# A change to a kernel

A Trainium2 kernel in Tile for eight cores. Each change is traced through the code before it is run; then its result is given, and at the end why.

## The inputs

From the reference program:

~~~python
kernel_name = 'mk_seq_preln_d1_jaxref_r8_8492e7'
~~~

The reference program's inputs, by name, type and shape, before any split over the cores:

~~~text
L0_attn_x: bfloat16 [2, 1024, 128]
L0_attn_h_filter: bfloat16 [4, 128]
L0_attn_g_filter: bfloat16 [4, 128]
L0_attn_h_synth: bfloat16 [4, 128]
L0_attn_g_synth: bfloat16 [4, 128]
L0_attn_norm_gamma: bfloat16 [128]
L0_attn_norm_beta: bfloat16 [128]
L0_ffn_gate_w: bfloat16 [16, 128]
L0_ffn_up_w: bfloat16 [16, 512, 128]
L0_ffn_up_b: bfloat16 [16, 512]
L0_ffn_gw: bfloat16 [16, 512, 128]
L0_ffn_gb: bfloat16 [16, 512]
L0_ffn_down_w: bfloat16 [16, 128, 512]
L0_ffn_down_b: bfloat16 [16, 128]
L0_ffn_sh_gate_w: bfloat16 [256, 128]
L0_ffn_sh_up_w: bfloat16 [256, 128]
L0_ffn_sh_down_w: bfloat16 [128, 256]
~~~

## The kernel

This version passes the check below. Parts that the changes do not touch are left out, as marked.

~~~python
import concourse.bass as bass
from concourse import mybir
F32 = mybir.dt.float32
F16 = mybir.dt.float16
BF16 = mybir.dt.bfloat16
I32 = mybir.dt.int32
ALU = mybir.AluOpType
ACT = mybir.ActivationFunctionType
G8 = [list(range(8))]
LN_EPS = 1e-5
ATT_EPS = 1e-6
CAP = 256
WARM = dict(wa=8, wb=0, wd=1, we=1, wf=2, wg=2, wi=6, wk=4, wl=1, ws0=1, ws1=5, ws2=4, wq=3, wp=3)
NPASS = 3
BIG = 4096
def input_shard_spec():
    e8 = ("core_a", "core_b", "hbm")
    return {
        "L0_attn_x": ("core_a", None, None),
        "L0_ffn_gate_w": (e8, None),
        "L0_ffn_up_w": (e8, None, None),
        "L0_ffn_up_b": (e8, None),
        "L0_ffn_gw": (e8, None, None),
        "L0_ffn_gb": (e8, None),
        "L0_ffn_down_w": (e8, None, None),
        "L0_ffn_down_b": (e8, None),
    }
def kernel(tc, ins, outs):
    nc = tc.nc
    with tc.manual_schedule():
        _body(tc, nc, ins, outs[0])
def _body(tc, nc, ins, out):
    V, S, P, T = nc.vector, nc.scalar, nc.gpsimd, nc.tensor
    x = ins["L0_attn_x"]
    ds = bass.ds
    with (
        tc.sbuf_pool(name="cst", bufs=1) as cp,
        tc.sbuf_pool(name="wrk", bufs=1) as wp,
        tc.psum_pool(name="ps", bufs=1) as pp,
    ):
        def ct(shape, dt, name):
            return cp.tile(shape, dt, name=name)
        def wt(shape, dt, name):
            return wp.tile(shape, dt, name=name)
        def ps1(shape, name, dt=F32):
            return pp.tile(shape, dt, name=name, tag="one", bufs=4)
        x2 = x[0, :, :]
        xt = ct([128, 4, 2, 128], BF16, "xt")
        xh = ct([64, 4, 128], BF16, "xh")
        V.memset(xh[:], 0.0)
        dz = ct([128, 512], BF16, "dz")
        V.memset(dz[:], 0.0)
        def warm(key, full):
            n = full.shape[-1]
            for i in range(WARM.get(key, 0)):
                T.matmul(full, lhsT=dz[:, 0:128], rhs=dz[:, 0:n], start=True, stop=True)
        wat = ps1([128, 512], "wat")
        warm("wa", wat[:])
        nc.sync.dma_start(out=xt[:], in_=x2.rearrange("(q p j) c -> p q j c", q=4, j=2))
        nc.sync.dma_start(out=xh[0:8, 1:4, :], in_=x2[0:768, :].rearrange("(q r) c -> r q c", r=256)[248:256])
# ... lines 61 to 69 left out
        uw = ct([128, 2, 4, 128], BF16, "uw")
        gw = ct([128, 2, 4, 128], BF16, "gw")
        dw = ct([128, 2, 512], BF16, "dw")
        nc.sync.dma_start(out=gw[:], in_=ins["L0_ffn_gw"][:, :, :].rearrange("e (t f) d -> f e t d", f=128))
        nc.sync.dma_start(out=uw[:], in_=ins["L0_ffn_up_w"][:, :, :].rearrange("e (t f) d -> f e t d", f=128))
        nc.sync.dma_start(out=dw[:], in_=ins["L0_ffn_down_w"][:, :, :].rearrange("e d f -> d e f"))
        gwr = ct([2, 128], BF16, "gwr")
        nc.sync.dma_start(out=gwr[:], in_=ins["L0_ffn_gate_w"][:, :])
        gam = ct([128, 128], BF16, "gam")
        bet = ct([128, 128], BF16, "bet")
        nc.sync.dma_start(out=bet[:], in_=ins["L0_attn_norm_beta"][:].partition_broadcast(128))
        nc.sync.dma_start(out=gam[:], in_=ins["L0_attn_norm_gamma"][:].partition_broadcast(128))
        brow = ct([16, 128], BF16, "brow")
        nc.sync.dma_start(out=brow[0:8, :], in_=ins["L0_ffn_gb"][:, :].rearrange("e (t f) -> (e t) f", f=128))
        nc.sync.dma_start(out=brow[8:16, :], in_=ins["L0_ffn_up_b"][:, :].rearrange("e (t f) -> (e t) f", f=128))
        shg = ct([128, 2, 128], BF16, "shg")
        shu = ct([128, 2, 128], BF16, "shu")
# ... lines 87 to 89 left out
        nc.sync.dma_start(out=shd[:], in_=ins["L0_ffn_sh_down_w"][:, :])
        def iota(shape, pattern, name, dt=F32, base=0, cm=0):
            t_ = ct(shape, dt, name)
            P.iota(t_[:], pattern=pattern, base=base, channel_multiplier=cm, allow_small_or_imprecise_dtypes=True)
            return t_
        irow = iota([128, 128], [[1, 128]], "irow")
        pcol = iota([128, 1], [[0, 1]], "pcol", cm=1)
        pi = iota([128, 2], [[0, 2]], "pi", dt=I32, cm=1)
# ... lines 98 to 102 left out
        pid = nc.partition_id()
# ... lines 104 to 106 left out
        idb = ct([128, 128], BF16, "idb")
        V.tensor_scalar(out=idb[:], in0=irow[:], scalar1=pcol[:], scalar2=None, op0=ALU.is_equal)
        V.tensor_scalar(out=idh[:], in0=irow[:], scalar1=pcol[:], scalar2=None, op0=ALU.is_equal)
        pi8 = ct([128, 2], I32, "pi8")
        V.tensor_scalar(out=pi8[:, 0:1], in0=pi[:, 0:1], scalar1=3, scalar2=None, op0=ALU.logical_shift_right)
        V.tensor_scalar(out=pi8[:, 1:2], in0=pi[:, 0:1], scalar1=63, scalar2=None, op0=ALU.bitwise_and)
# ... lines 113 to 130 left out
        mv1 = wt([128, 3, 2], F32, "mv1")
        V.memset(mv1[:], 0.0)
        kvc = wt([128, 10], F32, "kvc")
        V.memset(kvc[:, 9:10], 0.0)
        P.memset(db[:], 0.0)
        nc.sync.dma_start(out=db[0:1, :], in_=ins["L0_ffn_down_b"][:, :].rearrange("e d -> (e d)").unsqueeze(0))
        hTa = ct([128, 8, 256], F16, "hTa")
        hNa = ct([128, 8, 256], F16, "hNa")
        eoa = [ct([128, 8, 128], F16, "eoa%d" % i) for i in range(4)]
        posd = nc.dram_tensor("posd", [8, 4, 128], F16, kind="Internal")
        posd = posd[:, :, :]
        fall = ct([128, 8, 2, 128], BF16, "fall")
        kva = ct([128, 8, 10], F32, "kva")
        xo = xt[:, ds(q, 1), :, :].rearrange("p a j c -> p (a j) c")
        xhq = xh[:, ds(q, 1), :].rearrange("p a c -> p (a c)")
        mkw = ct([128, 136], F32, "mkw")
        P.tensor_copy(mkw[:], msk1[:, ds(q * 128, 136)])
        mk2 = ct([128, 67], F32, "mk2")
        P.tensor_copy(mk2[:], msk3[:, ds(q * 64, 67)])
        st1 = wt([128, 3, 6], F32, "st1")
        for j in range(2):
# ... lines 152 to 156 left out
        V.bn_stats(out=st1[0:64, 2, :], in_=xhq)
        V.bn_aggr(out=mv1[0:64, 2, :], in_=st1[0:64, 2, :])
# ... lines 159 to 163 left out
        D = ct([128, 18, 128], F16, "D")
# ... lines 165 to 175 left out
        P.tensor_scalar(out=D[:, 3, :], in0=idh[:], scalar1=fT[:, 3:4], scalar2=None, op0=ALU.mult)
        V.tensor_scalar(out=xnh[:], in0=xhq, scalar1=mv1[0:64, 2, 0:1], scalar2=rs1[0:64, 2:3], op0=ALU.subtract, op1=ALU.mult)
# ... lines 178 to 186 left out
        DH = [D[:, k, :] for k in range(4)]
        DG = [D[:, 4 + k, :] for k in range(4)]
        DHS = [D[:, 8 + k, :] for k in range(5)]
        DGS = [D[:, 13 + k, :] for k in range(5)]
# ... lines 191 to 197 left out
        V.tensor_tensor(out=fS[:, :, 3:5], in0=f2[:, :, 0:3:2], in1=f2[:, :, 1:4:2], op=ALU.add)
        V.tensor_tensor(out=fS[:, :, 1:2], in0=f2[:, :, 1:2], in1=f2[:, :, 2:3], op=ALU.add)
        V.tensor_copy(fS[:, :, 0:3:2], f2[:, :, 0:4:3])
        l1s = wt([128, 136], F16, "l1s")
        V.tensor_tensor(out=l1s[:], in0=l1p, in1=mkw[:], op=ALU.mult)
# ... lines 203 to 215 left out
        warm("wf", kvf[:])
        def mkD(i, eng):
            if eng is S:
                S.mul(D[:, 8 + i, :], idh[:], fS[:, i // 5, i % 5:i % 5 + 1])
            else:
                V.tensor_scalar(out=D[:, 8 + i, :], in0=idh[:], scalar1=fS[:, i // 5, i % 5:i % 5 + 1], scalar2=None, op0=ALU.mult)
# ... lines 222 to 225 left out
        S.activation(reN[:], ltN, ACT.Relu)
        S.copy(vN[:, 0:128], ltN)
        qN = wt([64, 128], F16, "qN")
        V.scalar_tensor_tensor(out=qN[:], in0=exN[:], scalar=1.0, in1=reN[:], op0=ALU.min, op1=ALU.add)
        bmask = ct([128, 128], F32, "bmask")
        V.tensor_scalar(out=bmask[:], in0=i8[:].rearrange("p a b -> p (a b)"), scalar1=pf8[:, 0:1],
                        scalar2=1.0 / 256, op0=ALU.is_equal, op1=ALU.mult)
        T.matmul(kvp, lhsT=qN[:], rhs=vN[:, 0:129], start=True, stop=True)
        kvb = wt([128, 128], F32, "kvb")
        V.tensor_tensor(out=kvb[:], in0=kvp[:, 0:128], in1=bmask[:], op=ALU.mult)
        S.copy(kvc[:, 8:9], kvp[:, 128:129])
        V.tensor_reduce(out=kvc[:, 0:8], in_=kvb[:].rearrange("p (a b) -> p b a", b=8), axis=mybir.AxisListType.X, op=ALU.add)
        with (
            tc.collective(replica_groups=G8, shared_outs=[kva[:], hTa[:], hNa[:], eoa[0][:], eoa[1][:], eoa[2][:], eoa[3][:], posd, fall[:]], sems=11) as cc,
        ):
            s_kv, s_hT, s_hN, s_pos, s_e0, s_e1, s_e2, s_e3, s_f0, s_f1, s_f2 = cc.sems
            s_eo = (s_e0, s_e1, s_e2, s_e3)
            cc.remote_dma_broadcast_einops(kva[:], kvc[:], remote_sem=s_kv, repeat="R p f -> S p R f")
            xob = wt([128, 2, 128], F32, "xob")
            P.tensor_tensor(out=xob[:], in0=xo, in1=bet[:].unsqueeze(1).broadcast_to([128, 2, 128]), op=ALU.add)
            zx = ct([128, 4, 9], F16, "zx")
            P.memset(zx[:], 0.0)
# ... lines 248 to 254 left out
            itab = ct([128, 256], F16, "itab")
            P.iota(itab[:], pattern=[[1, 256]], base=0, channel_multiplier=0, allow_small_or_imprecise_dtypes=True)
            itab2 = ct([128, 256, 2], F16, "itab2")
            P.iota(itab2[:], pattern=[[1, 256], [0, 2]], base=0, channel_multiplier=0, allow_small_or_imprecise_dtypes=True)
            itab4 = ct([128, 256, 4], F16, "itab4")
            P.iota(itab4[:], pattern=[[1, 256], [0, 4]], base=0, channel_multiplier=0, allow_small_or_imprecise_dtypes=True)
            with tc.psum_pool(name="pw", bufs=1) as pw:
                gps = pw.tile([128, 18], BF16, name="gps", tag="w", bufs=2)
                h1p = ps1([128, 130], "h1p")
                for k in range(4):
                    T.matmul(h1p[:], lhsT=DG[k], rhs=xnT[:, ds(5 + k, 130, 2)], start=(k == 0), stop=(k == 3))
                h2p = ps1([128, 67], "h2p")
                for k in range(4):
                    T.matmul(h2p[:], lhsT=DG[k], rhs=l1s[:, ds(k, 67, 2)], start=(k == 0), stop=(k == 3))
                T.transpose(gps[:, 0:2], gwr[:], idb[0:2, 0:2])
                T.transpose(gps[:, 2:18], brow[:], idb[0:16, 0:16])
                lwf = [ps1([128, 512], "lw%d" % i) for i in range(2)]
                lw = [f_[:, 0:65] for f_ in lwf]
                reT = wt([128, 67], F32, "reT")
                V.tensor_scalar(out=reT[:], in0=ltT[:], scalar1=0.0, scalar2=None, op0=ALU.max)
                exT = wt([128, 67], F32, "exT")
                S.activation(exT[:], ltT[:], ACT.Exp)
                wN = ct([128, 2], F16, "wN")
                V.tensor_copy(wN[:], gps[:, 0:2])
                wsq = wt([128, 2], F16, "wsq")
                V.tensor_tensor(out=wsq[:], in0=wN[:], in1=wN[:], op=ALU.mult)
                nps = ps1([128, 1], "nps")
                for e in range(2):
                    T.matmul(nps[:], lhsT=wsq[:, e:e + 1].broadcast_to([128, 128]), rhs=onesh[:, 0:1], start=(e == 0), stop=(e == 1))
                bnd = wt([128, 1], F32, "bnd")
                warm("wg", lwf[0][:])
                qT = wt([128, 67], F16, "qT")
                V.scalar_tensor_tensor(out=qT[:], in0=exT[:], scalar=1.0, in1=reT[:], op0=ALU.min, op1=ALU.add)
# ... lines 288 to 292 left out
                V.tensor_tensor(out=h1s[:], in0=h1p[:], in1=mkw[:, 2:132], op=ALU.mult)
                gwT = ct([128, 2, 512], BF16, "gwT")
                uwT = ct([128, 2, 512], BF16, "uwT")
                dwT = ct([128, 2, 512], BF16, "dwT")
                shT = ct([128, 512], BF16, "shT")
                shdT = ct([128, 256], BF16, "shdT")
                def wtrans(dst, srcs, name):
                    pt_ = pw.tile([128, 512], BF16, name=name, tag="w", bufs=2)
                    for i, s_ in enumerate(srcs):
                        T.transpose(pt_[:, 128 * i:128 * i + 128], s_, idb[:])
                    S.copy(dst, pt_[:, 0:128 * len(srcs)])
                S.activation(bnd[:], nps[:], ACT.Ln, scale=128 * 1.05, bias=epst[:, 1:2])
                S.activation(bnd[:], bnd[:], ACT.Exp, scale=0.5)
                gsb = ct([128, 18], F32, "gsb")
                V.tensor_copy(gsb[:], gps[:])
                cc.wait_inc(s_kv, 16, acquire=[kva[:]])
                kvs = wt([128, 9], F32, "kvs")
                V.tensor_reduce(out=kvs[:], in_=kva[:, ds(b4 * 4, 4), 0:9].rearrange("p r f -> p f r"), axis=mybir.AxisListType.X, op=ALU.add)
                zm = wt([128, 128], F16, "zm")
                V.tensor_scalar(out=zm[:], in0=bmask[:], scalar1=kvs[:, 8:9], scalar2=None, op0=ALU.mult)
                kvm = wt([128, 128], F16, "kvm")
                V.scalar_tensor_tensor(out=kvm[:].rearrange("p (a b) -> p a b", b=8), in0=bmask[:].rearrange("p (a b) -> p a b", b=8), scalar=256.0,
                                       in1=kvs[:, 0:8].unsqueeze(1).broadcast_to([128, 16, 8]), op0=ALU.mult, op1=ALU.mult)
                lo = [pw.tile([128, 128], F32, name="lo%d" % i, tag="lo%d" % i, bufs=1) for i in range(2)]
                taps1 = (((3, 0), (4, 1)), ((0, 0), (1, 1), (2, 2)))
                for par in range(2):
                    for i, (c, o) in enumerate(taps1[par]):
                        T.matmul(lw[par], lhsT=DGS[c], rhs=h2s[:, o:o + 65], start=(i == 0), stop=False)
                den = ps1([128, 67], "den")
                num = ps1([128, 67], "num")
                T.matmul(den[:], lhsT=zm[:], rhs=qT[:], start=True, stop=True)
# ... lines 324 to 327 left out
                for par in range(2):
                    T.matmul(lo[par][:], lhsT=xnT[:, ds(8 + par, 128, 2)], rhs=idh[:], start=True, stop=False)
                    for c, o in taps0[par]:
                        T.matmul(lo[par][:], lhsT=h1s[:, o:o + 128], rhs=DGS[c], start=False, stop=False)
# ... lines 332 to 335 left out
                S.preload_act_table_set("abs_reciprocal_sqrt_and_small")
                wtrans(shT[:], [shg[:, 0, :], shg[:, 1, :], shu[:, 0, :], shu[:, 1, :]], "shp")
                V.tensor_tensor(out=at[:], in0=num[:], in1=rd[:], op=ALU.mult)
                wtrans(shdT[:], [shd[:, 0:128], shd[:, 128:256]], "shdp")
                W0 = lambda: wtrans(gwT[:, 0, :], [gw[:, 0, t, :] for t in range(4)], "gwp0")
                W1 = lambda: wtrans(uwT[:, 0, :], [uw[:, 0, t, :] for t in range(4)], "uwp0")
                W2 = lambda: wtrans(gwT[:, 1, :], [gw[:, 1, t, :] for t in range(4)], "gwp1")
                l1w = wt([128, 130], F16, "l1w")
                for par in range(2):
                    n_ = len(taps1[par])
                    for i, (c, o) in enumerate(taps1[par]):
                        T.matmul(lw[par], lhsT=DHS[c], rhs=at[:, o:o + 65], start=False, stop=(i == n_ - 1))
                    V.tensor_tensor(out=l1w[:].rearrange("c (i s) -> c s i", s=2)[:, par, :], in0=lw[par],
# ... lines 349 to 361 left out
                h16 = wt([128, 256], F16, "h16")
                hT = wt([128, 256], F16, "hT")
                for j in range(2):
                    V.bn_stats(out=st2[:, j, :], in_=lo[j][:])
# ... lines 366 to 368 left out
                for j in range(2):
                    V.scalar_tensor_tensor(out=ya[:, j, :], in0=lo[j][:], scalar=mv2[:, j, 0:1], in1=gam[:], op0=ALU.subtract, op1=ALU.mult)
                for j in range(2):
                    V.scalar_tensor_tensor(out=x1[:, j, :], in0=ya[:, j, :], scalar=rs2[:, j:j + 1], in1=xob[:, j, :], op0=ALU.mult, op1=ALU.add)
                W0()
                W1()
                sgu = [ps1([128, 512], "sgu%d" % i) for i in range(2)]
                warm("wi", sgu[0][:])
                for j in range(2):
                    V.bn_stats(out=st3[:, j, :], in_=x1[:, j, :])
                for j in range(2):
                    V.bn_aggr(out=mv3[:, j, :], in_=st3[:, j, :])
                    S.activation(rs3[:, j:j + 1], mv3[:, j, 1:2], ACT.Abs_reciprocal_sqrt, bias=epst[:, 0:1])
                hps = [ps1([128, 128], "hps%d" % j, F16) for j in range(2)]
                for j in range(2):
                    V.tensor_scalar(out=h16[:, 128 * j:128 * j + 128], in0=x1[:, j, :], scalar1=mv3[:, j, 0:1], scalar2=rs3[:, j:j + 1],
                                    op0=ALU.subtract, op1=ALU.mult)
                    T.transpose(hps[j][:], h16[:, 128 * j:128 * j + 128], idh[:])
                S.copy(hT[:, 0:128], hps[0][:])
                V.tensor_copy(hT[:, 128:256], hps[1][:])
                S.preload_act_table_set("silu_and_others")
                cc.remote_dma_broadcast_einops(hTa[:], hT[:], remote_sem=s_hT, repeat="R p f -> S p R f")
                cc.remote_dma_broadcast_einops(hNa[:], h16[:], remote_sem=s_hN, repeat="R p f -> S p R f")
                for i in range(2):
                    for t in range(2):
                        T.matmul(sgu[i][:, 256 * t:256 * t + 256], lhsT=shT[:, 256 * i + 128 * t:256 * i + 128 * t + 128], rhs=hT[:], start=True, stop=True)
                ssl = wt([128, 512], F16, "ssl")
                S.activation(ssl[:], sgu[0][:], ACT.Silu)
                W2()
                lgf = ps1([128, 512], "lgn")
                warm("wk", lgf[:])
                wB = ct([128, 128], F16, "wB")
                V.tensor_copy(wB[:].rearrange("p (e k) -> p e k", e=2), wN[:].unsqueeze(2).broadcast_to([128, 2, 64]))
                step = wt([128, NPASS], F32, "step")
                for i in range(NPASS):
                    V.tensor_scalar(out=step[:, i:i + 1], in0=bnd[:], scalar1=2.0 / 64 ** (i + 1), scalar2=None, op0=ALU.mult)
                kst = wt([128, NPASS], F32, "kst")
                V.tensor_scalar(out=kst[:], in0=step[:], scalar1=pf8[:, 1:2], scalar2=None, op0=ALU.mult)
                thr = wt([128, NPASS], F32, "thr")
                V.tensor_tensor(out=thr[:, 0:1], in0=kst[:, 0:1], in1=bnd[:], op=ALU.subtract)
                qn = wt([128, 3], F32, "qn")
                cfin = wt([128, 2], F32, "cfin")
                V.scalar_tensor_tensor(out=cfin[:, 0:1], in0=bnd[:], scalar=-1.0, in1=step[:, 0:1], op0=ALU.mult, op1=ALU.subtract)
                V.tensor_tensor(out=qn[:, 0:1], in0=cfin[:, 0:1], in1=kst[:, 1:2], op=ALU.add)
                V.tensor_tensor(out=cfin[:, 0:1], in0=cfin[:, 0:1], in1=step[:, 1:2], op=ALU.subtract)
                V.tensor_tensor(out=qn[:, 2:3], in0=cfin[:, 0:1], in1=kst[:, 2:3], op=ALU.add)
                V.tensor_tensor(out=cfin[:, 1:2], in0=cfin[:, 0:1], in1=step[:, 2:3], op=ALU.subtract)
                bhalf = ct([128, 128], F16, "bhalf")
                V.tensor_copy(bhalf[:].rearrange("p (e k) -> p e k", e=2), hm[:, :, 0:64])
# ... lines 418 to 431 left out
                ubig_n = ct([128, 128], F16, "ubig_n")
                for dst_, src_ in ((umat_n, umat), (uimat_n, uimat), (ubig_n, ubig)):
                    P.tensor_scalar(out=dst_[:], in0=src_[:], scalar1=-1.0, scalar2=None, op0=ALU.mult)
                slot = ct([128, 2], F32, "slot")
                V.tensor_scalar(out=slot[:, 0:1], in0=pcol[:], scalar1=0.0, scalar2=None, op0=ALU.add)
                V.tensor_scalar(out=slot[:, 1:2], in0=pcol[:], scalar1=128.0, scalar2=None, op0=ALU.add)
                sac = wt([128, 512], F16, "sac")
                V.tensor_tensor(out=sac[:], in0=sgu[1][:], in1=ssl[:], op=ALU.mult)
            with tc.psum_pool(name="pl", bufs=1, reuse_waits="tile") as pl:
                def ps2(shape, name, dt=F32):
                    return pl.tile(shape, dt, name=name, tag="two", bufs=2)
                cc.wait_inc(s_hT, 16, acquire=[hTa[:]])
                lgB = [ps2([128, 1024], "lgB%d" % i) for i in range(2)]
                for c in range(4):
                    T.matmul(lgB[c // 2][:, 512 * (c % 2):512 * (c % 2) + 512], lhsT=wB[:],
                             rhs=hTa[:, 2 * c:2 * c + 2, :].rearrange("p a b -> p (a b)"), start=True, stop=True)
                lgn = lgf[:, 0:32].rearrange("p (a b) -> p a b", b=2)
                warm("wl", lgf[:])
                for r in range(8):
                    for par in range(2):
                        T.matmul(lgn[:, 2 * r + par, :], lhsT=hTa[:, r, 128 * par:128 * par + 128], rhs=wN[:], start=True, stop=True)
                lgs = wt([128, 2, 2, 8], F32, "lgs")
                jkD = wt([128, 1024], F16, "jkD")
                jkA = wt([128, 1024], F16, "jkA")
                cnt = wt([128, 2, NPASS], F32, "cnt")
                flg = wt([128, NPASS], F16, "flg")
                acc = wt([128, 2, 2, 2], F32, "acc")
                lohi = wt([128, 2, 2], F32, "lohi")
                nns, nnes = [], []
                for i in range(NPASS):
                    V.tensor_scalar(out=jkD[:], in0=lgB[0][:], scalar1=thr[:, i:i + 1], scalar2=CAP - 512.0 - 1024.0, op0=ALU.is_lt, op1=ALU.add,
                                    accum_out=cnt[:, 0, i:i + 1])
                    S.activation(jkA[:], lgB[1][:], ACT.Sign, scale=-1.0, bias=thr[:, i:i + 1], accum_out=cnt[:, 1, i:i + 1])
                    pt_ = ps1([128, 512], "wsp%d" % i, BF16)
                    for t in range(4):
                        T.transpose(pt_[:, 128 * t:128 * t + 128], uw[:, 1, t, :] if i == 0 else dw[:, i - 1, 128 * t:128 * t + 128], idb[:])
# ... lines 468 to 488 left out
                    for e in range(2):
                        T.matmul(nne[:, e:e + 1], lhsT=hm[:, e, :], rhs=flg[:, i:i + 1], start=True, stop=True)
                    if i + 1 < NPASS:
                        V.scalar_tensor_tensor(out=thr[:, i + 1:i + 2], in0=nn, scalar=step[:, i:i + 1], in1=qn[:, i:i + 1], op0=ALU.mult, op1=ALU.add)
                    else:
                        V.scalar_tensor_tensor(out=lohi[:], in0=nne.unsqueeze(1).broadcast_to([128, 2, 2]), scalar=step[:, i:i + 1], in1=acc[:, 1],
                                               op0=ALU.mult, op1=ALU.add)
                mk = wt([128, 2, 2, 2, 8], F16, "mk")
                for i in range(2):
                    V.tensor_tensor(out=mk[:, :, i], in0=lgs[:], in1=lohi[:, i, :].unsqueeze(1).unsqueeze(3).broadcast_to([128, 2, 2, 8]), op=ALU.is_ge)
                mkf = mk[:].rearrange("p a h e r -> p a (h e) r")
                V.tensor_tensor(out=zx[:, :, 1:9], in0=mk[:, 0].rearrange("p h e r -> p (h e) r"), in1=mk[:, 1].rearrange("p h e r -> p (h e) r"), op=ALU.add)
                xs = wt([128, 4, 9], F16, "xs")
                V.tensor_tensor_scan(out=xs[:].rearrange("p e k -> p (e k)"), data0=rmask[:].rearrange("p e k -> p (e k)"),
                                     data1=zx[:].rearrange("p e k -> p (e k)"), initial=0.0, op0=ALU.mult, op1=ALU.add)
                ppf = ps1([128, 512], "pps")
                pps = ppf[:, 0:64].rearrange("p (c a r) -> p c a r", c=4, a=2)
                warm("wq", ppf[:])
                both = [pps[:, :, par, :] for par in range(2)]
                tie = [pps[:, 2:4, par, :] for par in range(2)]
                T.matmul(ppf[:, 0:64], lhsT=onesh[:, 0:128], rhs=cbig[:], start=True, stop=False)
                for par in range(2):
                    T.matmul(both[par], lhsT=ubig[:], rhs=mkf[:, par], start=False, stop=False)
# ... lines 512 to 514 left out
                for par in range(2):
                    T.matmul(tie[par], lhsT=ones_n[:], rhs=xs[:, 0:2, 0:8], start=False, stop=False)
                    T.matmul(tie[par], lhsT=onesh[:, 0:128], rhs=xs[:, 0:2, 8:9].broadcast_to([128, 2, 8]), start=False, stop=False)
                    T.matmul(both[par], lhsT=onesh[:, 0:128], rhs=xs[:, :, 0:8], start=False, stop=(par == 1))
                xgf = [ps1([128, 512], "xg0")]
                xg = [xgf[0][:, 0:256]]
                warm("wp", xgf[0][:])
                pose = wt([128, 2, 16], F16, "pose")
                V.tensor_reduce(out=pose[:].rearrange("p e k -> p (e k)"), in_=ppf[:, 0:64].rearrange("p (c k) -> p k c", c=2),
                                axis=mybir.AxisListType.X, op=ALU.min)
                posf = wt([128, 2, 2], F32, "posf")
                S.copy(posf[:], pose[:, :, 14:16])
                cols = [[None] * 16, [None] * 16]
                def pool_cols(e, j0, n):
                    for j in range(j0, j0 + n):
                        pm1 = ct([128, 256], F16, "pm%d_%d" % (e, j))
                        P.tensor_scalar(out=pm1[:], in0=itab[:], scalar1=posf[:, e, j - 14:j - 13], scalar2=None, op0=ALU.is_equal)
                        cols[e][j] = pm1[:]
                pool_cols(0, 14, 2)
                pos16 = wt([128, 32], F16, "pos16")
                S.copy(pos16[:].rearrange("p (r e a) -> p e a r", e=2, a=2), pose[:].rearrange("p e (a r) -> p e a r", a=2))
                ptp = ps1([32, 128], "ptp", F16)
                T.transpose(ptp[:], pos16[:], idh[:])
                posT = wt([32, 128], F16, "posT")
                S.copy(posT[:], ptp[:])
                cc.remote_dma_broadcast_einops(posd, posT[:], remote_sem=s_pos, rearrange="R (S g) p -> S R g p")
                cc.wait_inc(s_pos, 16, acquire=[posd])
                posB = ct([128, 2, 8, 2, 128], F16, "posB")
                for e in range(2):
                    nc.sync.dma_start(out=posB[:, e].rearrange("k r a p -> k r (a p)"),
                                      in_=posd[:, 2 * e:2 * e + 2, :].rearrange("r a p -> r (a p)").unsqueeze(0).broadcast_to([128, 8, 256]))
            with tc.psum_pool(name="pg", bufs=1, reuse_waits="tile") as pg:
                cc.wait_inc(s_hN, 16, acquire=[hNa[:]])
                def onehots(e, j0, n):
                    pm = ct([128, 256, n], F16, "pm%d_%d" % (e, j0))
                    V.tensor_tensor(out=pm[:], in0=(itab2 if n == 2 else itab4)[:], in1=pose[:, e, j0:j0 + n].unsqueeze(1).broadcast_to([128, 256, n]), op=ALU.is_equal)
                    for j in range(n):
                        cols[e][j0 + j] = pm[:, :, j]
                for j0, n in ((0, 2), (2, 4), (6, 4), (10, 2), (12, 2)):
                    onehots(0, j0, n)
                for j0 in (0, 4, 8):
                    onehots(1, j0, 4)
                onehots(1, 12, 2)
                pool_cols(1, 14, 2)
                def gather(e, xg, js):
                    for j in js:
                        par, r = j // 8, j % 8
                        T.matmul(xg, lhsT=hNa[:, r, 128 * par:128 * par + 128], rhs=cols[e][j], start=(j == 0), stop=(j == 15))
                xin = [wt([128, 256], F16, "xin%d" % e) for e in range(2)]
                sc = [wt([128, 2], F32, "sc%d" % e) for e in range(2)]
                eo = [wt([128, 128], F16, "eo%d" % i) for i in range(4)]
                acts = [[], []]
                gu = [[], []]
                def score(e):
                    lsp = ps1([128, 2], "lsp%d" % e)
                    for h in range(2):
                        T.matmul(lsp[:, h:h + 1], lhsT=xin[e][:, 128 * h:128 * h + 128], rhs=wN[:, e:e + 1], start=True, stop=True)
                    S.activation(sc[e][:], lsp[:], ACT.Tanh, scale=0.5)
                    V.tensor_scalar(out=sc[e][:], in0=sc[e][:], scalar1=0.5, scalar2=0.5, op0=ALU.mult, op1=ALU.add)
                def gate_up(e):
                    for t2 in range(2):
                        for wT in (gwT, uwT):
                            g_ = pg.tile([128, 512], F32, name="gu%d%d" % (e, len(gu[e])), tag="g", bufs=4)
                            for i in range(2):
                                t = 2 * t2 + i
                                T.matmul(g_[:, 256 * i:256 * i + 256], lhsT=wT[:, e, 128 * t:128 * t + 128], rhs=xin[e][:], start=True, stop=True)
                            gu[e].append(g_)
                def act(e):
                    for t in range(4):
                        sl = wt([128, 256], F16, "sl%d%d" % (e, t))
                        c = slice(256 * (t % 2), 256 * (t % 2) + 256)
                        S.activation(sl[:], gu[e][2 * (t // 2)][:, c], ACT.Silu, bias=gsb[:, 2 + 4 * e + t:3 + 4 * e + t])
                        ac = wt([128, 256], F16, "ac%d%d" % (e, t))
                        V.scalar_tensor_tensor(out=ac[:], in0=gu[e][2 * (t // 2) + 1][:, c], scalar=gsb[:, 10 + 4 * e + t:11 + 4 * e + t],
                                               in1=sl[:], op0=ALU.add, op1=ALU.mult)
                        acts[e].append(ac)
                def down(e, mid=None):
                    ep = [ps1([128, 128], "ep%d%d" % (e, h)) for h in range(2)]
                    for h in range(2):
# ... lines 594 to 601 left out
                    for i in (2 * e, 2 * e + 1):
                        cc.remote_dma_broadcast_einops(eoa[i][:], eo[i][:], remote_sem=s_eo[i], repeat="R p f -> S p R f")
                pt = ct([128, 2, 2, 8, 2, 128], F16, "pt")
                def tokrows(e, h):
                    V.tensor_scalar(out=pt[:, h, e].rearrange("p a b c -> p (a b c)"), in0=posB[:, e].rearrange("p a b c -> p (a b c)"),
                                    scalar1=slot[:, h:h + 1], scalar2=None, op0=ALU.is_equal)
                gather(0, xg[0], range(16))
                S.copy(xin[0][:], xg[0])
                xg.append(ps1([128, 256], "xg1")[:])
                gather(1, xg[1], range(4))
                score(0)
                gate_up(0)
                act(0)
                gather(1, xg[1], range(4, 16))
                S.copy(xin[1][:], xg[1])
                tokrows(0, 0)
                tokrows(0, 1)
# ... lines 619 to 623 left out
                fo = [wt([128, 128], BF16, "fo%d" % i) for i in range(2)]
                def combine(i, par, rs=range(8)):
                    e, h = i // 2, i % 2
                    for R in rs:
                        T.matmul(fin[par][:], lhsT=pt[:, h, e, R, par, :], rhs=eoa[i][:, R, :], start=False, stop=(i == 3 and R == 7))
                def arrived(i):
                    cc.wait_inc(s_eo[i], 16, acquire=[eoa[i][:]])
                for par in range(2):
                    for t in range(2):
# ... lines 633 to 654 left out
                for h in range(2):
                    cc.remote_dma_broadcast_einops(fall[halves[h], :, 1, :], fo[1][halves[h], :], remote_sem=(s_f1, s_f2)[h], repeat="R p f -> S p R f")
                cc.wait_inc(s_f0, 16, acquire=[fall[:, :, 0, :]])
                for h in range(2):
                    cc.wait_inc((s_f1, s_f2)[h], 16, acquire=[fall[halves[h], :, 1, :]])
                    nc.sync.dma_start(out=outp[halves[h]], in_=fall[halves[h]].rearrange("p r a f -> p r (a f)"))
~~~

## The check

Each version is built for the chip and then run in the instruction-level simulator with its race detector on. The run must end, and the outputs must be finite and agree with the reference within bounds. A version can fail by a data race, a semaphore race, a deadlock, NaN or inf, wrong values, a read of memory that it has not written, or a refusal by the build. The simulator fills memory that was never written with NaN and refuses most reads of bytes that still belong to an earlier tile. Tile gives a tile its slot at its first write; tiles of one tag take their slots in the order in which the code first writes them, while other ready work may be reordered; a deadlock over slots is found when the kernel is built.

## Change 1, to the kernel above

~~~diff
--- before.py
+++ after.py
@@ -10,14 +10,13 @@
 LN_EPS = 1e-5
 ATT_EPS = 1e-6
 CAP = 256
-WARM = dict(wa=8, wb=0, wd=1, we=1, wf=2, wg=2, wi=6, wk=4, wl=1, ws0=1, ws1=5, ws2=4, wq=3, wp=3)
+WARM = dict(wa=8, wb=0, wd=0, we=1, wf=2, wg=2, wi=6, wk=5, wl=1, ws0=1, ws1=5, ws2=4, wq=0, wp=1)
 NPASS = 3
 BIG = 4096
 def input_shard_spec():
     e8 = ("core_a", "core_b", "hbm")
     return {
         "L0_attn_x": ("core_a", None, None),
-        "L0_ffn_gate_w": (e8, None),
         "L0_ffn_up_w": (e8, None, None),
         "L0_ffn_up_b": (e8, None),
         "L0_ffn_gw": (e8, None, None),
@@ -50,6 +49,8 @@
         V.memset(xh[:], 0.0)
         dz = ct([128, 512], BF16, "dz")
         V.memset(dz[:], 0.0)
+        lgr = ct([128, 8, 256], F16, "lgr")
+        V.memset(lgr[:], 0.0)
         def warm(key, full):
             n = full.shape[-1]
             for i in range(WARM.get(key, 0)):
@@ -73,7 +74,7 @@
         nc.sync.dma_start(out=gw[:], in_=ins["L0_ffn_gw"][:, :, :].rearrange("e (t f) d -> f e t d", f=128))
         nc.sync.dma_start(out=uw[:], in_=ins["L0_ffn_up_w"][:, :, :].rearrange("e (t f) d -> f e t d", f=128))
         nc.sync.dma_start(out=dw[:], in_=ins["L0_ffn_down_w"][:, :, :].rearrange("e d f -> d e f"))
-        gwr = ct([2, 128], BF16, "gwr")
+        gwr = ct([16, 128], BF16, "gwr")
         nc.sync.dma_start(out=gwr[:], in_=ins["L0_ffn_gate_w"][:, :])
         gam = ct([128, 128], BF16, "gam")
         bet = ct([128, 128], BF16, "bet")
@@ -134,7 +135,8 @@
         V.memset(kvc[:, 9:10], 0.0)
         P.memset(db[:], 0.0)
         nc.sync.dma_start(out=db[0:1, :], in_=ins["L0_ffn_down_b"][:, :].rearrange("e d -> (e d)").unsqueeze(0))
-        hTa = ct([128, 8, 256], F16, "hTa")
+        wall = ct([128, 48], F16, "wall")
+        V.memset(wall[:], 0.0)
         hNa = ct([128, 8, 256], F16, "hNa")
         eoa = [ct([128, 8, 128], F16, "eoa%d" % i) for i in range(4)]
         posd = nc.dram_tensor("posd", [8, 4, 128], F16, kind="Internal")
@@ -236,9 +238,9 @@
         S.copy(kvc[:, 8:9], kvp[:, 128:129])
         V.tensor_reduce(out=kvc[:, 0:8], in_=kvb[:].rearrange("p (a b) -> p b a", b=8), axis=mybir.AxisListType.X, op=ALU.add)
         with (
-            tc.collective(replica_groups=G8, shared_outs=[kva[:], hTa[:], hNa[:], eoa[0][:], eoa[1][:], eoa[2][:], eoa[3][:], posd, fall[:]], sems=11) as cc,
+            tc.collective(replica_groups=G8, shared_outs=[kva[:], lgr[0:2], lgr[2:4], hNa[:], eoa[0][:], eoa[1][:], eoa[2][:], eoa[3][:], posd, fall[:]], sems=12) as cc,
         ):
-            s_kv, s_hT, s_hN, s_pos, s_e0, s_e1, s_e2, s_e3, s_f0, s_f1, s_f2 = cc.sems
+            s_kv, s_lh, s_ll, s_hN, s_pos, s_e0, s_e1, s_e2, s_e3, s_f0, s_f1, s_f2 = cc.sems
             s_eo = (s_e0, s_e1, s_e2, s_e3)
             cc.remote_dma_broadcast_einops(kva[:], kvc[:], remote_sem=s_kv, repeat="R p f -> S p R f")
             xob = wt([128, 2, 128], F32, "xob")
@@ -259,15 +261,15 @@
             itab4 = ct([128, 256, 4], F16, "itab4")
             P.iota(itab4[:], pattern=[[1, 256], [0, 4]], base=0, channel_multiplier=0, allow_small_or_imprecise_dtypes=True)
             with tc.psum_pool(name="pw", bufs=1) as pw:
-                gps = pw.tile([128, 18], BF16, name="gps", tag="w", bufs=2)
+                gps = pw.tile([128, 32], BF16, name="gps", tag="w", bufs=2)
                 h1p = ps1([128, 130], "h1p")
                 for k in range(4):
                     T.matmul(h1p[:], lhsT=DG[k], rhs=xnT[:, ds(5 + k, 130, 2)], start=(k == 0), stop=(k == 3))
                 h2p = ps1([128, 67], "h2p")
                 for k in range(4):
                     T.matmul(h2p[:], lhsT=DG[k], rhs=l1s[:, ds(k, 67, 2)], start=(k == 0), stop=(k == 3))
-                T.transpose(gps[:, 0:2], gwr[:], idb[0:2, 0:2])
-                T.transpose(gps[:, 2:18], brow[:], idb[0:16, 0:16])
+                T.transpose(gps[:, 0:16], gwr[:], idb[0:16, 0:16])
+                T.transpose(gps[:, 16:32], brow[:], idb[0:16, 0:16])
                 lwf = [ps1([128, 512], "lw%d" % i) for i in range(2)]
                 lw = [f_[:, 0:65] for f_ in lwf]
                 reT = wt([128, 67], F32, "reT")
@@ -275,7 +277,8 @@
                 exT = wt([128, 67], F32, "exT")
                 S.activation(exT[:], ltT[:], ACT.Exp)
                 wN = ct([128, 2], F16, "wN")
-                V.tensor_copy(wN[:], gps[:, 0:2])
+                V.tensor_copy(wN[:], gps[:, ds(pid * 2, 2)])
+                V.tensor_copy(wall[:].rearrange("p (a b) -> p a b", b=16)[:, 0:3:2, :], gps[:, 0:16].unsqueeze(1).broadcast_to([128, 2, 16]))
                 wsq = wt([128, 2], F16, "wsq")
                 V.tensor_tensor(out=wsq[:], in0=wN[:], in1=wN[:], op=ALU.mult)
                 nps = ps1([128, 1], "nps")
@@ -304,7 +307,7 @@
                 S.activation(bnd[:], nps[:], ACT.Ln, scale=128 * 1.05, bias=epst[:, 1:2])
                 S.activation(bnd[:], bnd[:], ACT.Exp, scale=0.5)
                 gsb = ct([128, 18], F32, "gsb")
-                V.tensor_copy(gsb[:], gps[:])
+                V.tensor_copy(gsb[:, 2:18], gps[:, 16:32])
                 cc.wait_inc(s_kv, 16, acquire=[kva[:]])
                 kvs = wt([128, 9], F32, "kvs")
                 V.tensor_reduce(out=kvs[:], in_=kva[:, ds(b4 * 4, 4), 0:9].rearrange("p r f -> p f r"), axis=mybir.AxisListType.X, op=ALU.add)
@@ -339,7 +342,6 @@
                 wtrans(shdT[:], [shd[:, 0:128], shd[:, 128:256]], "shdp")
                 W0 = lambda: wtrans(gwT[:, 0, :], [gw[:, 0, t, :] for t in range(4)], "gwp0")
                 W1 = lambda: wtrans(uwT[:, 0, :], [uw[:, 0, t, :] for t in range(4)], "uwp0")
-                W2 = lambda: wtrans(gwT[:, 1, :], [gw[:, 1, t, :] for t in range(4)], "gwp1")
                 l1w = wt([128, 130], F16, "l1w")
                 for par in range(2):
                     n_ = len(taps1[par])
@@ -372,8 +374,8 @@
                     V.scalar_tensor_tensor(out=x1[:, j, :], in0=ya[:, j, :], scalar=rs2[:, j:j + 1], in1=xob[:, j, :], op0=ALU.mult, op1=ALU.add)
                 W0()
                 W1()
-                sgu = [ps1([128, 512], "sgu%d" % i) for i in range(2)]
-                warm("wi", sgu[0][:])
+                lgf0 = ps1([128, 512], "lgown")
+                warm("wi", lgf0[:])
                 for j in range(2):
                     V.bn_stats(out=st3[:, j, :], in_=x1[:, j, :])
                 for j in range(2):
@@ -386,19 +388,25 @@
                     T.transpose(hps[j][:], h16[:, 128 * j:128 * j + 128], idh[:])
                 S.copy(hT[:, 0:128], hps[0][:])
                 V.tensor_copy(hT[:, 128:256], hps[1][:])
+                lgo = lgf0[0:48, 0:256]
+                T.matmul(lgo, lhsT=wall[:], rhs=hT[:], start=True, stop=True)
+                lhi = wt([48, 256], F16, "lhi")
+                llo = wt([48, 256], F16, "llo")
+                S.copy(lhi[:], lgo)
+                cc.remote_dma_broadcast_einops(lgr[0:2], lhi[0:16], remote_sem=s_lh, rearrange="R (S e) f -> S e R f")
+                V.tensor_tensor(out=llo[32:48], in0=lgo[32:48], in1=lhi[32:48], op=ALU.subtract)
+                cc.remote_dma_broadcast_einops(lgr[2:4], llo[32:48], remote_sem=s_ll, rearrange="R (S e) f -> S e R f")
                 S.preload_act_table_set("silu_and_others")
-                cc.remote_dma_broadcast_einops(hTa[:], hT[:], remote_sem=s_hT, repeat="R p f -> S p R f")
                 cc.remote_dma_broadcast_einops(hNa[:], h16[:], remote_sem=s_hN, repeat="R p f -> S p R f")
-                for i in range(2):
-                    for t in range(2):
-                        T.matmul(sgu[i][:, 256 * t:256 * t + 256], lhsT=shT[:, 256 * i + 128 * t:256 * i + 128 * t + 128], rhs=hT[:], start=True, stop=True)
-                ssl = wt([128, 512], F16, "ssl")
-                S.activation(ssl[:], sgu[0][:], ACT.Silu)
-                W2()
                 lgf = ps1([128, 512], "lgn")
                 warm("wk", lgf[:])
-                wB = ct([128, 128], F16, "wB")
-                V.tensor_copy(wB[:].rearrange("p (e k) -> p e k", e=2), wN[:].unsqueeze(2).broadcast_to([128, 2, 64]))
+                sel = ct([128, 128], F16, "sel")
+                V.tensor_scalar(out=pi8[:, 0:1], in0=pi[:, 0:1], scalar1=1, scalar2=None, op0=ALU.bitwise_and)
+                podd = wt([128, 2], F32, "podd")
+                V.tensor_scalar(out=sel[:], in0=irow[:], scalar1=64.0, scalar2=None, op0=ALU.is_ge)
+                V.tensor_copy(podd[:, 0:1], pi8[:, 0:1])
+                V.tensor_scalar(out=podd[:, 1:2], in0=pcol[:], scalar1=4.0, scalar2=None, op0=ALU.is_lt)
+                V.tensor_scalar(out=sel[:], in0=sel[:], scalar1=podd[:, 0:1], scalar2=podd[:, 1:2], op0=ALU.is_equal, op1=ALU.mult)
                 step = wt([128, NPASS], F32, "step")
                 for i in range(NPASS):
                     V.tensor_scalar(out=step[:, i:i + 1], in0=bnd[:], scalar1=2.0 / 64 ** (i + 1), scalar2=None, op0=ALU.mult)
@@ -435,21 +443,20 @@
                 slot = ct([128, 2], F32, "slot")
                 V.tensor_scalar(out=slot[:, 0:1], in0=pcol[:], scalar1=0.0, scalar2=None, op0=ALU.add)
                 V.tensor_scalar(out=slot[:, 1:2], in0=pcol[:], scalar1=128.0, scalar2=None, op0=ALU.add)
-                sac = wt([128, 512], F16, "sac")
-                V.tensor_tensor(out=sac[:], in0=sgu[1][:], in1=ssl[:], op=ALU.mult)
             with tc.psum_pool(name="pl", bufs=1, reuse_waits="tile") as pl:
                 def ps2(shape, name, dt=F32):
                     return pl.tile(shape, dt, name=name, tag="two", bufs=2)
-                cc.wait_inc(s_hT, 16, acquire=[hTa[:]])
+                cc.wait_inc(s_lh, 16, acquire=[lgr[0:2]])
+                cc.wait_inc(s_ll, 16, acquire=[lgr[2:4]])
                 lgB = [ps2([128, 1024], "lgB%d" % i) for i in range(2)]
                 for c in range(4):
-                    T.matmul(lgB[c // 2][:, 512 * (c % 2):512 * (c % 2) + 512], lhsT=wB[:],
-                             rhs=hTa[:, 2 * c:2 * c + 2, :].rearrange("p a b -> p (a b)"), start=True, stop=True)
+                    T.matmul(lgB[c // 2][:, 512 * (c % 2):512 * (c % 2) + 512], lhsT=sel[:],
+                             rhs=lgr[:, 2 * c:2 * c + 2, :].rearrange("p a b -> p (a b)"), start=True, stop=True)
                 lgn = lgf[:, 0:32].rearrange("p (a b) -> p a b", b=2)
                 warm("wl", lgf[:])
                 for r in range(8):
                     for par in range(2):
-                        T.matmul(lgn[:, 2 * r + par, :], lhsT=hTa[:, r, 128 * par:128 * par + 128], rhs=wN[:], start=True, stop=True)
+                        T.matmul(lgn[:, 2 * r + par, :], lhsT=lgr[:, r, 128 * par:128 * par + 128], rhs=sel[:, 0:128:64], start=True, stop=True)
                 lgs = wt([128, 2, 2, 8], F32, "lgs")
                 jkD = wt([128, 1024], F16, "jkD")
                 jkA = wt([128, 1024], F16, "jkA")
@@ -501,6 +508,14 @@
                 xs = wt([128, 4, 9], F16, "xs")
                 V.tensor_tensor_scan(out=xs[:].rearrange("p e k -> p (e k)"), data0=rmask[:].rearrange("p e k -> p (e k)"),
                                      data1=zx[:].rearrange("p e k -> p (e k)"), initial=0.0, op0=ALU.mult, op1=ALU.add)
+                sgu = [ps1([128, 512], "sgu%d" % i) for i in range(2)]
+                for i in range(2):
+                    for t in range(2):
+                        T.matmul(sgu[i][:, 256 * t:256 * t + 256], lhsT=shT[:, 256 * i + 128 * t:256 * i + 128 * t + 128], rhs=hT[:], start=True, stop=True)
+                ssl = wt([128, 512], F16, "ssl")
+                S.activation(ssl[:], sgu[0][:], ACT.Silu)
+                ssu = wt([128, 512], F16, "ssu")
+                S.copy(ssu[:], sgu[1][:])
                 ppf = ps1([128, 512], "pps")
                 pps = ppf[:, 0:64].rearrange("p (c a r) -> p c a r", c=4, a=2)
                 warm("wq", ppf[:])
@@ -518,6 +533,9 @@
                     T.matmul(both[par], lhsT=onesh[:, 0:128], rhs=xs[:, :, 0:8], start=False, stop=(par == 1))
                 xgf = [ps1([128, 512], "xg0")]
                 xg = [xgf[0][:, 0:256]]
+                gwp1 = ps1([128, 512], "gwp1", BF16)
+                for t in range(4):
+                    T.transpose(gwp1[:, 128 * t:128 * t + 128], gw[:, 1, t, :], idb[:])
                 warm("wp", xgf[0][:])
                 pose = wt([128, 2, 16], F16, "pose")
                 V.tensor_reduce(out=pose[:].rearrange("p e k -> p (e k)"), in_=ppf[:, 0:64].rearrange("p (c k) -> p k c", c=2),
@@ -537,6 +555,7 @@
                 T.transpose(ptp[:], pos16[:], idh[:])
                 posT = wt([32, 128], F16, "posT")
                 S.copy(posT[:], ptp[:])
+                S.copy(gwT[:, 1, :], gwp1[:])
                 cc.remote_dma_broadcast_einops(posd, posT[:], remote_sem=s_pos, rearrange="R (S g) p -> S R g p")
                 cc.wait_inc(s_pos, 16, acquire=[posd])
                 posB = ct([128, 2, 8, 2, 128], F16, "posB")
@@ -550,16 +569,18 @@
                     V.tensor_tensor(out=pm[:], in0=(itab2 if n == 2 else itab4)[:], in1=pose[:, e, j0:j0 + n].unsqueeze(1).broadcast_to([128, 256, n]), op=ALU.is_equal)
                     for j in range(n):
                         cols[e][j0 + j] = pm[:, :, j]
-                for j0, n in ((0, 2), (2, 4), (6, 4), (10, 2), (12, 2)):
-                    onehots(0, j0, n)
+                for j0 in range(0, 14, 2):
+                    onehots(0, j0, 2)
                 for j0 in (0, 4, 8):
                     onehots(1, j0, 4)
                 onehots(1, 12, 2)
                 pool_cols(1, 14, 2)
-                def gather(e, xg, js):
+                sac = wt([128, 512], F16, "sac")
+                P.tensor_tensor(out=sac[:], in0=ssu[:], in1=ssl[:], op=ALU.mult)
+                def gather(e, xg, js, last=15):
                     for j in js:
                         par, r = j // 8, j % 8
-                        T.matmul(xg, lhsT=hNa[:, r, 128 * par:128 * par + 128], rhs=cols[e][j], start=(j == 0), stop=(j == 15))
+                        T.matmul(xg, lhsT=hNa[:, r, 128 * par:128 * par + 128], rhs=cols[e][j], start=(j == 0), stop=(j == last))
                 xin = [wt([128, 256], F16, "xin%d" % e) for e in range(2)]
                 sc = [wt([128, 2], F32, "sc%d" % e) for e in range(2)]
                 eo = [wt([128, 128], F16, "eo%d" % i) for i in range(4)]
@@ -605,7 +626,7 @@
                 def tokrows(e, h):
                     V.tensor_scalar(out=pt[:, h, e].rearrange("p a b c -> p (a b c)"), in0=posB[:, e].rearrange("p a b c -> p (a b c)"),
                                     scalar1=slot[:, h:h + 1], scalar2=None, op0=ALU.is_equal)
-                gather(0, xg[0], range(16))
+                gather(0, xg[0], (*range(10), 14, 10, 11, 15, 12, 13), 13)
                 S.copy(xin[0][:], xg[0])
                 xg.append(ps1([128, 256], "xg1")[:])
                 gather(1, xg[1], range(4))
~~~

### Trace

1. Hunks in order.
 - `WARM`: `wd` 1→0, `wk` 4→5, `wq` 3→0, `wp` 3→1. `L0_ffn_gate_w` leaves the shard spec.
 - New `lgr` [128,8,256] F16, zeroed on V. `gwr` grows to 16 rows.
 - `hTa` is dropped; `wall` [128,48] is added and zeroed. The collective gets `lgr[0:2]`, `lgr[2:4]`, 12 sems, and `s_lh`/`s_ll` for `s_hT`.
 - `gps` is 32 wide, with transposes at 0:16 and 16:32. `wN` is read at `ds(pid * 2, 2)`. `wall` is filled, and `gsb` takes columns 2:18 only.
 - `W2` is removed; `lgf0` (tag "one") replaces the early `sgu`. New `lgo`, `lhi`, `llo` and two sends.
 - `sel`/`podd` replace `wB`; `pi8[:, 0:1]` is rewritten. `lgB`/`lgn` are built from `lgr` and `sel`.
 - `sgu` and `ssl` move after the scan, where `ssu` is added. `gwp1` goes to tag "one", with a later copy to `gwT[:, 1, :]`.
 - One-hots of expert 0 come in pairs, `sac` runs on P, and gather 0 is reordered.

2. Warm counts. Does a zero count leave a tile unwritten? `ppf` gets its first write from `T.matmul(ppf[:, 0:64], ... start=True`, and only columns 0:64 are read. `xg0` gets one warm, then the gather starts at j=0 with `start=(j == 0)`. The `wd` call is in a left-out line; its tile is not visible, and a warm product carries no data.

3. Gate weights. The spec gave each of eight cores 2 rows, so the unsharded tensor has 16 rows and `gwr` [16,128] fits. The transpose gives [128,16] in `gps[:, 0:16]`, and `brow` lands in 16:32. Each run is even in length and starts on a 4-byte boundary, which the Trainium skill's PSUM page asks of 2-byte transposes. Their bit clearing leaves data in place.

4. `wN` at a register offset. For pid 0, 3 and 7 the columns are 0:2, 6:8 and 14:16, all inside the 32-wide tile and all written. It is a bf16 read of PSUM by V, legal at its element size. Does core pid own experts 2·pid and 2·pid+1? `x` is split by `core_a` alone, and `kva[:, ds(b4 * 4, 4)]` sums four consecutive ranks per batch, which agrees with `core_a` as the major axis. The order of the two minor axes is not printed; the natural order fits. The definition of `q`, `b4` and any bound on `pid` are in left-out lines.

5. `gsb` columns 0:2 are now unwritten. Readers: `2 + 4 * e + t` spans 2..9 and `10 + 4 * e + t` spans 10..17. No printed line reads 0:2.

6. `wall`. `[:, 0:3:2, :]` on a (3,16) view picks blocks 0 and 2; block 1 stays zero from the memset. `lgo` [48,256] = `wall`ᵀ·`hT`: rows 0:16 logits, 16:32 zeros, 32:48 logits again. The product stays within one bank: 256 fp32 are 1 KiB.

7. Hi and lo. S writes all 48 rows of `lhi`; V then computes `llo[32:48]` from PSUM rows 32:48 and `lhi[32:48]`, all starting at partition 32. Can S and V touch the bank together? V reads `lhi`, so it waits for the S copy; that data dependency orders them. Only `llo[32:48]` is sent, and those rows are written.

8. The sends. `"R (S e) f -> S e R f"` with 16 source rows gives S=8, e=2. Core 3 receives source rows 6 and 7 at `lgr[e, R, :]`; core 0 receives 0 and 1, core 7 receives 14 and 15. The destination [2,8,256] matches `lgr[0:2]`, and the lo send uses `lgr[2:4]`. Each stream has its own semaphore, so neither wait can be met by the other's increments.

9. Could a remote write land before the local `V.memset(lgr[:], 0.0)`? A sender's `lhi` depends on its `cc.wait_inc(s_kv, 16, acquire=[kva[:]])`, which needs every core's `kvc`. Each `kvc[:, 0:8]` is written by a V reduction far behind the memset on V's FIFO, with Tile tracking the earlier write. The slices are also declared in `shared_outs`. The order holds. The reading matmul follows both acquires and covers 128 rows: 0:4 arrived, 4:128 zero.

10. `sel`. Its first value is 1 for columns ≥64; `is_equal` with p&1, times p<4. Rows 0 and 2 are one on columns 0:64, rows 1 and 3 on 64:128, the rest zero. So `lgB` is hi+lo of expert 0 in the lower half and expert 1 in the upper half, as `wB` gave. `sel[:, 0:128:64]` takes columns 0 and 64, giving the two experts to `lgn`. Both use the same hi and lo with fp32 sums, so counting and masks agree. Does F16 rounding shift the selection? The residual keeps about 22 bits, finer than the last threshold step of `bnd`·2/64³.

11. `pi8[:, 0:1]` is overwritten. Visible later consumers use `pf8`, a different tile. Readers in the left-out region between are not visible; the write is on V and Tile orders it after earlier reads. `podd`'s two columns are both F32, so the two pointer scalars share a dtype.

12. Slots of "one" (4). The early run is `lgf0`, `hps0`, `hps1`, `lgn`, where `sgu0`, `hps0`, `hps1`, `sgu1` stood. `lgf0` frees after `llo`. The late first-write order is `sgu0`, `sgu1`, `pps`, `gwp1`, `xg0`, `ptp`, since the `gwp1` transposes precede the `wp` warm. With slots a, b, c, d: `xg0` takes a after the Silu, and `ptp` takes b after `S.copy(ssu[:], sgu[1][:])`. Does ACT block? Its order is Silu, `ssu`, then `posf`, which needs `pose` from V, which needs the `pps` matmuls; PE issues those before `gwp1` and the `xg0` warm. No cycle. `xg1` takes c after the reduction.

13. `W2` removal. `gwT[:, 1, :]` is now written by `S.copy(gwT[:, 1, :], gwp1[:])`; `gate_up(1)` is not printed, but `gate_up` is defined after this copy, so any call comes later. `gwp1` is BF16, 1 KiB, in a 2 KiB bank. The bank total stays at 4+4 in every phase.

14. `sac` on P reads `ssu` and `ssl`, both SBUF, so GpSimd's lack of PSUM access is respected. `hT` and `shT` remain single-write tiles, so the later shared-expert matmuls read the same values.

15. Gather 0. The sequence 0..9, 14, 10, 11, 15, 12, 13 visits 16 indices once each, starts at 0 and stops at 13. `onehots(0, j0, 2)` for 0, 2, ..., 12 fills 0..13; `pool_cols(0, 14, 2)` fills 14 and 15. Gather 1 keeps the default stop at 15. Names `pm0_0`..`pm0_15` do not collide.

16. Space grows by about 2.3 KiB of SBUF (`ssu`, `lhi`, `llo` and small tiles), as `lgr` replaces `hTa`.

17. Weighing. No printed line yields a fault. The riskiest new access is the remote fill of `lgr` over a memset tile; the all-core dependency through `s_kv` closes it. What remains is the rank order behind `pid * 2` and the left-out lines. The forecast is that the version passes.

Verdict before the run: it passes the check (chance of passing: 82 in 100).

### Result

The version passed the check.

## Why change 1 passed

A near version failed with a data race:

~~~text
concourse.bass_interp.WorkerRaceCondition: Worker process crashed during simulation: 1 (exit code 1), 2 (exit code 1), 3 (exit code 1), 4 (exit code 1), 5 (exit code 1), 6 (exit code 1), 7 (exit code 1), 8 (exit code 1)
Worker 1 raised bass_rust.RaceCondition: Multi-core race on lgr_201: prior op issued by core 0, current op issued by core 5 (detected on core 0)
WRITE(lgr_201) without proper synchronization with prior op WRITE(lgr_201) which is core 0 Pool instruction #34, but this WRITE is only synchronized with core 0 Pool instructions through #23.
[cut]
~~~

From that version to this one:

~~~diff
--- before.py
+++ after.py
@@ -50,4 +50,6 @@
         dz = ct([128, 512], BF16, "dz")
         V.memset(dz[:], 0.0)
+        lgr = ct([128, 8, 256], F16, "lgr")
+        V.memset(lgr[:], 0.0)
         def warm(key, full):
             n = full.shape[-1]
@@ -134,5 +136,4 @@
         P.memset(db[:], 0.0)
         nc.sync.dma_start(out=db[0:1, :], in_=ins["L0_ffn_down_b"][:, :].rearrange("e d -> (e d)").unsqueeze(0))
-        lgr = ct([128, 8, 256], F16, "lgr")
         wall = ct([128, 48], F16, "wall")
         V.memset(wall[:], 0.0)
@@ -260,5 +261,4 @@
             itab4 = ct([128, 256, 4], F16, "itab4")
             P.iota(itab4[:], pattern=[[1, 256], [0, 4]], base=0, channel_multiplier=0, allow_small_or_imprecise_dtypes=True)
-            P.memset(lgr[:], 0.0)
             with tc.psum_pool(name="pw", bufs=1) as pw:
                 gps = pw.tile([128, 32], BF16, name="gps", tag="w", bufs=2)
~~~

The riskiest place is the zero fill of `lgr`, because eight cores push `lhi` and `llo` rows into it. Every receiver's fill must be ordered before any peer's push. Here `V.memset(lgr[:], 0.0)` stands at the top of the body on the Vector queue, ahead of the reduction into `kvc[:, 0:8]`. That `kvc` is then broadcast into every core's `kva`. A peer's push of `lhi` follows, by data, its reads of `kva` after `cc.wait_inc(s_kv, 16, acquire=[kva[:]])`: `kvs`, `zm`/`kvm`, the attention path, `x1`, `h16`, `hT`, `lgo`, `lhi`. All eight contributions of 2 make the 16, so the owner's fill precedes the push.

The near version filled it with `P.memset(lgr[:], 0.0)` after the `kva` send. The message says core 5's write to `lgr` conflicts with core 0's Pool instruction #34, while it is ordered only after Pool instructions through #23. #34 is that memset: the three diff hunks move only it and the `ct` call of `lgr`, and with the fill moved the race is gone. Nothing that a peer waits for before its push to `lgr` came after it: `kva` carried only earlier Pool work. The deciding rule, that a push must be ordered after the receiver's earlier write, comes from the message.

On a chip. No chip run of this version is shown, and a pass in the simulator leaves that open.

The trace in hindsight. The forecast was right. Step 9 decided it and named the right chain: memset, `kvc`, the `s_kv` exchange, then `lhi`. Its "`acquire=[kva[:]]`" orders this core's later accesses of `kva`; the send depends on it through `kvs` and the data after it, which the step left unstated.
Step 16 is false: "about 2.3 KiB of SBUF (`ssu`, `lhi`, `llo` and small tiles)". `ssu` is 1024 bytes and `lhi` and `llo` 512 each, 2048; `wall` 96 and `podd` 8 make 2152, about 2.1 KiB before padding.
Steps 4, 11 and 13 rested on what is not printed: the rank order behind `pid * 2`, other readers of `pi8`, and `gate_up(1)`. The pass settles the values for the simulator.

To carry over. When a local fill initialises a buffer that peers push into, check that the fill precedes something every peer must wait for before its push, such as an earlier all-core exchange. Being before the push in the owner's code is not enough.
